# A change to a kernel

A Trainium2 kernel in Tile for eight cores. Each change is traced through the code before it is run; then its result is given, and at the end why.

## The reference

~~~python
import numpy as np
import jax
import jax.numpy as jnp
def _softmax(x, axis=-1):
    return jax.nn.softmax(x, axis=axis)
def _gelu(x):
    return jax.nn.gelu(x, approximate=True)
def _silu(x):
    return jax.nn.silu(x)
def _sigmoid(x):
    return jax.nn.sigmoid(x)
def _layernorm(x, axis=-1, eps=1e-05):
    m = jnp.mean(x, axis=axis, keepdims=True)
    v = jnp.var(x, axis=axis, keepdims=True)
    return (x - m) / jnp.sqrt(v + eps)
def _scatter_add(tgt, idx, src, axis=0):
    return tgt.at[idx].add(src)
def _segment_sum(src, seg, n):
    return jax.ops.segment_sum(src, seg, n)
kernel_name = 'mk_rec_standalone_d1_rec_r8_53cfa7'
def setup_float32(seed: int=0):
    np.random.seed(seed)
    _w = jnp.asarray
    def _rec_inputs():
        import jax
        import jax.numpy as jnp
        _rk = jax.random.key(0)
        r_x = -0.000392918 + 0.999932 * jax.random.normal(jax.random.fold_in(_rk, 1), (2048, 32, 64), jnp.float32)
        return r_x
    r_x = _rec_inputs()
    def _L0_rec_setup():
        import jax, jax.numpy as jnp
        import numpy as np
        BATCH = 1024
        NUM_FIELDS = 32
        EMBED_DIM = 64
        NUM_IX = NUM_FIELDS * (NUM_FIELDS - 1) // 2
        key = jax.random.key(0)
        kx, kk = jax.random.split(key)
        x = jax.random.normal(kx, (BATCH, NUM_FIELDS, EMBED_DIM), dtype=jnp.float32)
        fan = EMBED_DIM + EMBED_DIM
        limit = float(np.sqrt(6.0 / fan))
        kernel = jax.random.uniform(kk, (EMBED_DIM, NUM_IX, EMBED_DIM), dtype=jnp.float32, minval=-limit, maxval=limit)
        return {'x': x, 'kernel': kernel}
    _L0_rec_all = _L0_rec_setup()
    _L0_rec_in = {k: v for k, v in _L0_rec_all.items() if k in ('kernel',)}
    del _L0_rec_all
    return {'r_x': r_x, 'L0_rec_kernel': _L0_rec_in['kernel']}
def reference_float32(r_x, L0_rec_kernel):
    import jax
    import jax.numpy as jnp
    def _L0_rec_ref(x, kernel):
        import jax, jax.numpy as jnp
        import numpy as np
        BATCH = 1024
        NUM_FIELDS = 32
        EMBED_DIM = 64
        NUM_IX = NUM_FIELDS * (NUM_FIELDS - 1) // 2
        num_fields = x.shape[1]
        row, col = np.triu_indices(num_fields, k=1)
        p = x[:, row]
        q = x[:, col]
        out = jnp.einsum('bni,oni,bno->bn', p, kernel, q)
        return out
    y = _L0_rec_ref(r_x, L0_rec_kernel)
    return y
_drawn_inputs = setup_float32
def setup_float32(seed=0):
    import zlib
    import numpy as np
    out = dict(_drawn_inputs(seed))
    spreads = {}
    factors = {}
    for name, (base, spread) in spreads.items():
        noise = np.random.default_rng([zlib.crc32(name.encode()), seed]).standard_normal(out[name].shape)
        drawn = base * np.exp(spread * noise) if base else spread * noise
        out[name] = jnp.asarray(drawn.astype(out[name].dtype))
    for name, factor in factors.items():
        out[name] = (out[name] * factor).astype(out[name].dtype)
    return out
def setup_inputs():
    return {k: jnp.asarray(v).astype(jnp.bfloat16) for k, v in setup_float32(0).items()}
def reference(**inputs):
    out = reference_float32(**{k: v.astype(jnp.float32) for k, v in inputs.items()})
    return jax.tree.map(lambda v: v.astype(jnp.bfloat16), out)
~~~

## The kernel

This version passes the check below.

~~~python
import ml_dtypes
import numpy as np
import concourse.bass as bass
import concourse.tile as tile
from concourse import mybir
F, E, B = 32, 64, 256
NIX = F * (F - 1) // 2
BF = mybir.dt.bfloat16
FP = mybir.dt.float32
def n0(r):
    return r * (F - 1) - r * (r - 1) // 2
def nof(r, c):
    return n0(r) + c - r - 1
CHUNKS = [(6, 15), (0, 5)]
def input_shard_spec():
    return {"r_x": (("core_a", "core_b", "hbm"), None, None)}
def chunk_plan(klo, khi):
    groups = []
    half = [[(k, c) for k in range(khi, klo - 1, -1) for c in range(17 + h * 0 + k - (15 - k) * (1 - h), 17 + k + h * (15 - k))] for h in (0, 1)]
    assert len(half[0]) == len(half[1])
    for i in range(0, len(half[0]), 2):
        groups.append([[("p", k, c) for k, c in half[h][i:i + 2]] for h in (0, 1)])
    diag = [("d", d, None) for d in range(khi // 2, klo // 2 - 1, -1)]
    for i in range(0, len(diag), 4):
        g = diag[i:i + 4]
        m = (len(g) + 1) // 2
        groups.append([g[:m], g[m:]])
    nlo, nhi = n0(2 * klo), n0(2 * khi + 2)
    slots = {}
    s = 0
    perm = {}
    for g in groups:
        for j in range(2):
            for h in range(2):
                if j < len(g[h]):
                    it = g[h][j]
                    slots[it] = s
                    for p in range(2):
                        if it[0] == "p":
                            n = nof(2 * it[1] + p, it[2])
                        else:
                            n = nof(4 * it[1] + 2 * p, 4 * it[1] + 2 * p + 1)
                        u, q, m = s // 128, s % 2, (s % 128) // 2
                        perm[(p, u, q * 64 + m)] = n - nlo
                    s += 1
    return groups, slots, s, perm, nlo, nhi
def kernel(tc, ins, outs):
    nc = tc.nc
    x, kern = ins["r_x"], ins["L0_rec_kernel"]
    out = outs[0]
    plans = [chunk_plan(*c) for c in CHUNKS]
    xf = x[:, :, :].rearrange("b f e -> b (f e)")
    kf = kern[:, :, :]
    with tc.sbuf_pool(name="const", bufs=1) as cp, tc.sbuf_pool(name="work", bufs=4) as wp, tc.psum_pool(name="acc", bufs=1) as accp, tc.psum_pool(name="mm", bufs=3) as mmp:
        xa = cp.tile([128, 16, B], BF, name="xa")
        xb = cp.tile([128, 16, B], BF, name="xb")
        xd = cp.tile([128, 8, B], BF, name="xd")
        sel = cp.tile([128, 127], BF, name="sel")
        nc.vector.memset(sel[:], 0.0)
        nc.vector.memset(sel[:, 63:64], 1.0)
        nc.sync.dma_start_transpose(xa[:], xf)
        nc.sync.dma_start(xb[0:64], xa[64:128])
        nc.sync.dma_start(xb[64:128], xa[0:64])
        nc.sync.dma_start(xd[0:64], xa[0:64, 0:16:2, :])
        nc.sync.dma_start(xd[64:128], xa[0:64, 1:16:2, :])
        kts = {}
        for k in range(15, -1, -1):
            ln = 16 - k
            nh = 2 if k < 15 else 1
            kt = cp.tile([128, 2 if k < 15 else 1, ln, E], BF, name=f"kt{k}")
            kts[k] = kt
            st = n0(2 * k)
            D = n0(2 * k + 1) - 1 - st
            for h in range(nh):
                o = st + h * (15 - k)
                for p in range(2 if k < 15 else 1):
                    nc.sync.dma_start(kt[h * 64:h * 64 + 64, p], kf[:, o + p * D:o + p * D + ln, :])
        perms = []
        for ci, (groups, slots, ns, perm, nlo, nhi) in enumerate(plans):
            nu = (ns + 127) // 128
            a = np.zeros((128, 2, nu, nhi - nlo), np.float32)
            for (p, u, s), n in perm.items():
                a[s, p, u, n] = 1.0
            t = nc.inline_tensor(a.astype(ml_dtypes.bfloat16).reshape(128, -1), name=f"permt{ci}")
            pt = cp.tile([128, 2, nu, nhi - nlo], BF, name=f"perm{ci}")
            nc.sync.dma_start(pt[:].rearrange("p a b c -> p (a b c)"), t[:, :])
            perms.append(pt)
        mine = cp.tile([128, 2, NIX], BF, name="mine")
        every = cp.tile([128, 8, 2 * NIX], BF, name="every")
        gi = 0
        for ci, (groups, slots, ns, perm, nlo, nhi) in enumerate(plans):
            nu = (ns + 127) // 128
            acc = [accp.tile([128, 2, B], FP, name=f"acc{p}") for p in range(2)]
            started = set()
            for g in groups:
                gi += 1
                nj = len(g[0])
                tp = mmp.tile([128, 2, 2, B], FP, name="tp")
                pr = wp.tile([128, 2, 2, B], BF, name="pr")
                for j in range(nj):
                    for p in range(2):
                        for h in range(2):
                            if j >= len(g[h]):
                                continue
                            kind, k, c = g[h][j]
                            dst = tp[p * 64:p * 64 + 64, h, j, :]
                            if kind == "p":
                                hs = h * 64
                                sl = c - (2 * k + 1) - h * (15 - k)
                                lhs = kts[k][hs:hs + 64, p, sl, :]
                                xs = xa if c % 2 == h else xb
                                rhs = xs[hs:hs + 64, c // 2, :]
                            else:
                                kk = 2 * k + p
                                lhs = kts[kk][0:64, 0, 0, :]
                                rhs = xb[0:64, kk, :]
                            nc.tensor.matmul(dst, lhs, rhs, start=True, stop=True, skip_group_check=True)
                if g[0][0][0] == "p":
                    ks = [g[0][j][1] for j in range(nj)]
                    src, kk = xa, ks
                else:
                    src, kk = xd, None
                staged = gi % 5 != 0
                if staged:
                    st = wp.tile([128, 2, 2, B], BF, name="st")
                    if len(g[1]) == nj:
                        nc.scalar.copy(st[:, :, 0:nj, :], tp[:, :, 0:nj, :])
                    else:
                        for h in range(2):
                            if g[h]:
                                nc.scalar.copy(st[:, h, 0:len(g[h]), :], tp[:, h, 0:len(g[h]), :])
                    inp = st
                else:
                    inp = tp
                for h in range(2) if kk is None or (nj == 2 and kk[0] != kk[1]) else [None]:
                    if kk is not None and h is None:
                        pa = xa[:, kk[0]:kk[0] + 1, :].unsqueeze(1).to_broadcast([128, 2, nj, B])
                        nc.vector.tensor_tensor(pr[:, :, 0:nj, :], inp[:, :, 0:nj, :], pa, op=mybir.AluOpType.mult)
                    elif kk is not None:
                        pa = xa[:, kk[h]:kk[h] + 1, :].to_broadcast([128, 2, B])
                        nc.vector.tensor_tensor(pr[:, :, h, :], inp[:, :, h, :], pa, op=mybir.AluOpType.mult)
                    else:
                        for j in range(len(g[h])):
                            d = g[h][j][1]
                            nc.vector.tensor_tensor(pr[:, h, j, :], inp[:, h, j, :], xd[:, d, :], op=mybir.AluOpType.mult)
                for j in range(nj):
                    for h in range(2):
                        if j >= len(g[h]):
                            continue
                        s = slots[g[h][j]]
                        u, q, m = s // 128, s % 2, (s % 128) // 2
                        for p in range(2):
                            nc.tensor.matmul(acc[p][q * 64:q * 64 + 64, u, :], sel[p * 64:p * 64 + 64, 63 - m:127 - m], pr[p * 64:p * 64 + 64, h, j, :],
                                             start=(p, q) not in started, stop=s >= ns - 2, skip_group_check=True)
                            started.add((p, q))
            accs = wp.tile([128, 2, 2, B], BF, name="accs")
            for p in range(2):
                nc.scalar.copy(accs[:, p, 0:nu, :], acc[p][:, 0:nu, :])
            op = mmp.tile([128, 2, 512], FP, name="tp")
            for bt in range(2):
                i = 0
                for p in range(2):
                    for u in range(nu):
                        nc.tensor.matmul(op[:, bt, 0:nhi - nlo], accs[:, p, u, bt * 128:bt * 128 + 128], perms[ci][:, p, u, :], start=i == 0, stop=i == 2 * nu - 1)
                        i += 1
                nc.vector.tensor_copy(mine[:, bt, nlo:nhi], op[:, bt, 0:nhi - nlo])
        with tc.collective(replica_groups=[list(range(8))], shared_outs=[every[:]], sems=1) as cc:
            (recv,) = cc.sems
            inc = cc.remote_dma_broadcast_einops(every[:], mine[:].rearrange("p a b -> p (a b)"), remote_sem=recv, repeat="R p f -> S p R f")
            cc.wait_inc(recv, inc, acquire=[every[:]])
        nc.sync.dma_start(out=out[:, :].rearrange("(r t p) n -> p r t n", r=8, t=2, p=128), in_=every[:].rearrange("p r (t n) -> p r t n", t=2))
~~~

## The check

Each version is built for the chip and then run in the instruction-level simulator with its race detector on. The run must end, and the outputs must be finite and agree with the reference within bounds. A version can fail by a data race, a semaphore race, a deadlock, NaN or inf, wrong values, a read of memory that it has not written, or a refusal by the build. The simulator fills memory that was never written with NaN and refuses most reads of bytes that still belong to an earlier tile. Tile gives a tile its slot at its first write; tiles of one tag take their slots in the order in which the code first writes them, while other ready work may be reordered; a deadlock over slots is found when the kernel is built. The race detector takes semaphore waits and drains, with what follows from them, as order. Queue order serves between TensorE's matmuls and transposes, except in the row-tile case below; on another engine it does not order a compute instruction's write after an earlier compute instruction's read, whatever the distance. It also counts as data races, when nothing orders them, two engines on one PSUM bank and 32-partition quadrant, reads included; two matmuls from different row tiles of one tiling mode into one bank and quadrant; and two Pool instructions in which different Q7 cores both read or both write the same 16 partitions, the cores being counted from each operand's start partition. A wait on an engine's compute instruction covers its earlier compute instructions. Most reads of SBUF or PSUM bytes last written under another tensor's name are refused, padding included.

## Change 1, to the kernel above

~~~diff
--- before.py
+++ after.py
@@ -3,169 +3,271 @@
 import concourse.bass as bass
 import concourse.tile as tile
 from concourse import mybir
+from concourse.masks import make_identity
+from concourse.replica_groups import get_cc_xor_peer_info
 F, E, B = 32, 64, 256
 NIX = F * (F - 1) // 2
 BF = mybir.dt.bfloat16
 FP = mybir.dt.float32
+MUL = mybir.AluOpType.mult
+ET = mybir.EngineType
+CHUNKS = [(4, 11), (0, 3), (12, 15)]
+LAG = 4
+HOLD = 3
+DIRECT = 13 / 62
 def n0(r):
     return r * (F - 1) - r * (r - 1) // 2
 def nof(r, c):
     return n0(r) + c - r - 1
-CHUNKS = [(6, 15), (0, 5)]
 def input_shard_spec():
     return {"r_x": (("core_a", "core_b", "hbm"), None, None)}
-def chunk_plan(klo, khi):
+class Group:
+    def __init__(self, ci):
+        self.ci = ci
+        self.cells = {}
+        self.diag = False
+def plan_chunk(ci, klo, khi):
     groups = []
-    half = [[(k, c) for k in range(khi, klo - 1, -1) for c in range(17 + h * 0 + k - (15 - k) * (1 - h), 17 + k + h * (15 - k))] for h in (0, 1)]
-    assert len(half[0]) == len(half[1])
-    for i in range(0, len(half[0]), 2):
-        groups.append([[("p", k, c) for k, c in half[h][i:i + 2]] for h in (0, 1)])
-    diag = [("d", d, None) for d in range(khi // 2, klo // 2 - 1, -1)]
-    for i in range(0, len(diag), 4):
-        g = diag[i:i + 4]
-        m = (len(g) + 1) // 2
-        groups.append([g[:m], g[m:]])
+    flat = [(k, j) for k in range(khi, klo - 1, -1) for j in range(1, 16 - k)]
+    for i in range(0, len(flat), 2):
+        g = Group(ci)
+        a, b = flat[i], flat[i + 1]
+        if b[0] < a[0]:
+            a, b = b, a
+        for jj, (k, j) in enumerate((a, b)):
+            for h in range(2):
+                g.cells[(h, jj)] = ("p", k, 2 * k + 2 * j + h)
+        groups.append(g)
+    dlo, dhi = klo // 2, khi // 2
+    g = Group(ci)
+    g.diag = True
+    for i, d in enumerate(range(dlo, dhi + 1)):
+        g.cells[(i // 2, i % 2)] = ("d", d, None)
+    groups.append(g)
     nlo, nhi = n0(2 * klo), n0(2 * khi + 2)
-    slots = {}
-    s = 0
-    perm = {}
+    slots, perm, s = {}, {}, 0
     for g in groups:
         for j in range(2):
             for h in range(2):
-                if j < len(g[h]):
-                    it = g[h][j]
-                    slots[it] = s
-                    for p in range(2):
-                        if it[0] == "p":
-                            n = nof(2 * it[1] + p, it[2])
-                        else:
-                            n = nof(4 * it[1] + 2 * p, 4 * it[1] + 2 * p + 1)
-                        u, q, m = s // 128, s % 2, (s % 128) // 2
-                        perm[(p, u, q * 64 + m)] = n - nlo
-                    s += 1
+                it = g.cells.get((h, j))
+                if it is None:
+                    continue
+                slots[it] = s
+                for p in range(2):
+                    if it[0] == "p":
+                        n = nof(2 * it[1] + p, it[2])
+                    else:
+                        n = nof(4 * it[1] + 2 * p, 4 * it[1] + 2 * p + 1)
+                    perm[(p, (s % 2) * 64 + s // 2)] = n - nlo
+                s += 1
+    assert s <= 128
     return groups, slots, s, perm, nlo, nhi
 def kernel(tc, ins, outs):
     nc = tc.nc
     x, kern = ins["r_x"], ins["L0_rec_kernel"]
     out = outs[0]
-    plans = [chunk_plan(*c) for c in CHUNKS]
-    xf = x[:, :, :].rearrange("b f e -> b (f e)")
-    kf = kern[:, :, :]
-    with tc.sbuf_pool(name="const", bufs=1) as cp, tc.sbuf_pool(name="work", bufs=4) as wp, tc.psum_pool(name="acc", bufs=1) as accp, tc.psum_pool(name="mm", bufs=3) as mmp:
+    plans = [plan_chunk(ci, *c) for ci, c in enumerate(CHUNKS)]
+    xf = x[:, :, :].rearrange("(t p) f e -> t p (f e)", p=128)
+    kap = kern[:, :, :]
+    with tc.sbuf_pool(name="const", bufs=1) as cp, tc.sbuf_pool(name="stp", bufs=4) as stp, tc.sbuf_pool(name="prp", bufs=LAG + HOLD + 3) as prp, tc.sbuf_pool(name="misc", bufs=2) as mp, tc.psum_pool(name="acc", bufs=1) as accp, tc.psum_pool(name="mms", bufs=2) as mms, tc.psum_pool(name="mmd", bufs=1) as mmd:
         xa = cp.tile([128, 16, B], BF, name="xa")
-        xb = cp.tile([128, 16, B], BF, name="xb")
         xd = cp.tile([128, 8, B], BF, name="xd")
         sel = cp.tile([128, 127], BF, name="sel")
+        ident = cp.tile([128, 128], BF, name="ident")
+        xn = [[cp.tile([128, 1024], BF, name=f"xn{hi}{t}") for t in range(2)] for hi in range(2)]
+        make_identity(nc, ident[:])
         nc.vector.memset(sel[:], 0.0)
         nc.vector.memset(sel[:, 63:64], 1.0)
-        nc.sync.dma_start_transpose(xa[:], xf)
-        nc.sync.dma_start(xb[0:64], xa[64:128])
-        nc.sync.dma_start(xb[64:128], xa[0:64])
-        nc.sync.dma_start(xd[0:64], xa[0:64, 0:16:2, :])
-        nc.sync.dma_start(xd[64:128], xa[0:64, 1:16:2, :])
         kts = {}
-        for k in range(15, -1, -1):
-            ln = 16 - k
-            nh = 2 if k < 15 else 1
-            kt = cp.tile([128, 2 if k < 15 else 1, ln, E], BF, name=f"kt{k}")
-            kts[k] = kt
-            st = n0(2 * k)
-            D = n0(2 * k + 1) - 1 - st
-            for h in range(nh):
-                o = st + h * (15 - k)
-                for p in range(2 if k < 15 else 1):
-                    nc.sync.dma_start(kt[h * 64:h * 64 + 64, p], kf[:, o + p * D:o + p * D + ln, :])
-        perms = []
-        for ci, (groups, slots, ns, perm, nlo, nhi) in enumerate(plans):
-            nu = (ns + 127) // 128
-            a = np.zeros((128, 2, nu, nhi - nlo), np.float32)
-            for (p, u, s), n in perm.items():
-                a[s, p, u, n] = 1.0
+        def load_x(hi, t, eng):
+            eng.dma_start(xn[hi][t][:], xf[t, :, hi * 1024:(hi + 1) * 1024])
+        def load_k(klo, khi):
+            nlo, nhi = n0(2 * klo), n0(2 * khi + 2)
+            kt = cp.tile([128, nhi - nlo, E], BF, name=f"kt{klo}")
+            for k in range(klo, khi + 1):
+                kts[k] = (kt, nlo)
+            src = bass.AP(kap.tensor, kap.offset + nlo * E, [[0, 2], [NIX * E, 64], [1, (nhi - nlo) * E]])
+            nc.sync.dma_start(kt[:].rearrange("p n e -> p (n e)"), src)
+        def kw(r, c, h):
+            kt, nlo = kts[r // 2]
+            return kt[h * 64:h * 64 + 64, nof(r, c) - nlo, :]
+        load_x(1, 0, nc.sync)
+        load_x(1, 1, nc.scalar)
+        load_k(11, 11)
+        load_k(10, 10)
+        load_k(9, 9)
+        load_x(0, 0, nc.sync)
+        load_x(0, 1, nc.sync)
+        load_k(8, 8)
+        load_k(6, 7)
+        load_k(4, 5)
+        for k in (3, 2, 1, 0):
+            load_k(k, k)
+        load_k(12, 15)
+        def load_xd(lo):
+            a = lo * 8
+            nc.sync.dma_start(xd[0:64, a // 2:a // 2 + 4, :], xa[0:64, a:a + 8:2, :])
+            nc.sync.dma_start(xd[64:128, a // 2:a // 2 + 4, :], xa[0:64, a + 1:a + 8:2, :])
+        perms = [cp.tile([128, 2, p[5] - p[4]], BF, name=f"perm{ci}") for ci, p in enumerate(plans)]
+        def load_perm(ci):
+            _, _, _, perm, nlo, nhi = plans[ci]
+            a = np.zeros((128, 2, nhi - nlo), np.float32)
+            for (p, s), n in perm.items():
+                a[s, p, n] = 1.0
             t = nc.inline_tensor(a.astype(ml_dtypes.bfloat16).reshape(128, -1), name=f"permt{ci}")
-            pt = cp.tile([128, 2, nu, nhi - nlo], BF, name=f"perm{ci}")
-            nc.sync.dma_start(pt[:].rearrange("p a b c -> p (a b c)"), t[:, :])
-            perms.append(pt)
-        mine = cp.tile([128, 2, NIX], BF, name="mine")
-        every = cp.tile([128, 8, 2 * NIX], BF, name="every")
-        gi = 0
-        for ci, (groups, slots, ns, perm, nlo, nhi) in enumerate(plans):
-            nu = (ns + 127) // 128
-            acc = [accp.tile([128, 2, B], FP, name=f"acc{p}") for p in range(2)]
-            started = set()
-            for g in groups:
-                gi += 1
-                nj = len(g[0])
-                tp = mmp.tile([128, 2, 2, B], FP, name="tp")
-                pr = wp.tile([128, 2, 2, B], BF, name="pr")
-                for j in range(nj):
+            nc.sync.dma_start(perms[ci][:].rearrange("p a c -> p (a c)"), t[:, :])
+        for ci in range(len(CHUNKS)):
+            load_perm(ci)
+        mine = [cp.tile([128, 2, p[5] - p[4]], BF, name=f"mine{ci}") for ci, p in enumerate(plans)]
+        every = [cp.tile([128, 8, 2, p[5] - p[4]], BF, name=f"every{ci}") for ci, p in enumerate(plans)]
+        def transposes(hi, k0, nk):
+            tp = mms.tile([128, nk, B], BF, name="tps")
+            for t in range(2):
+                for k in range(nk):
+                    nc.tensor.transpose(tp[:, k, t * 128:t * 128 + 128], xn[hi][t][:, (k0 + k - 8 * hi) * 128:(k0 + k - 8 * hi + 1) * 128], ident[:])
+            for i, k in enumerate(range(nk - 2, -1, -2)):
+                eng = nc.vector.tensor_copy if i % 2 else nc.scalar.copy
+                eng(xa[:, k0 + k:k0 + k + 2, :], tp[:, k:k + 2, :])
+        groups = [g for p in plans for g in p[0]]
+        ng = len(groups)
+        acc = {}
+        started = set()
+        def direct(gi):
+            g = groups[gi]
+            if g.diag:
+                return False
+            return int((gi + 1) * DIRECT + 0.5) > int(gi * DIRECT + 0.5)
+        prod, src = {}, {}
+        def mm1(gi):
+            g = groups[gi]
+            pool, nm = (mmd, "tpd") if direct(gi) else (mms, "tps")
+            tp = pool.tile([128, 2, 2, B], FP, name=nm)
+            src[gi] = tp
+            for j in range(2):
+                for p in range(2):
+                    for h in range(2):
+                        it = g.cells.get((h, j))
+                        if it is None:
+                            continue
+                        dst = tp[p * 64:p * 64 + 64, h, j, :]
+                        if it[0] == "p":
+                            _, k, c = it
+                            hs = h * 64
+                            lhs = kw(2 * k + p, c, h)
+                            rhs = xa[hs:hs + 64, c // 2, :]
+                        else:
+                            kk = 2 * it[1] + p
+                            lhs = kw(2 * kk, 2 * kk + 1, 1)
+                            rhs = xa[64:128, kk, :]
+                        nc.tensor.matmul(dst, lhs, rhs, start=True, stop=True, skip_group_check=True)
+        def partner(g):
+            if g.diag:
+                d = [it[1] for it in g.cells.values()]
+                return xd[:, d[0]:d[0] + len(d), :]
+            k0, k1 = g.cells[(0, 0)][1], g.cells[(0, 1)][1]
+            ap = xa[:, k0:k0 + 1, :] if k0 == k1 else xa[:, k0:k1 + 1, :]
+            if k0 == k1:
+                ap = ap.to_broadcast([128, 2, B])
+            return ap.unsqueeze(1).to_broadcast([128, 2, 2, B])
+        def view(g, t):
+            if g.diag:
+                return t[:].rearrange("p h j b -> p (h j) b")[:, 0:len(g.cells), :]
+            return t[:]
+        def stage(gi):
+            g = groups[gi]
+            if not direct(gi):
+                st = stp.tile([128, 2, 2, B], BF, name="st")
+                nc.scalar.copy(view(g, st), view(g, src[gi]))
+                src[gi] = st
+        def mult(gi):
+            g = groups[gi]
+            pr = prp.tile([128, 2, 2, B], BF, name="pr")
+            nc.vector.tensor_tensor(view(g, pr), view(g, src[gi]), partner(g), op=MUL)
+            prod[gi] = pr
+        def red(gi):
+            g = groups[gi]
+            ci = g.ci
+            _, slots, ns, _, _, _ = plans[ci]
+            if ci not in acc:
+                acc[ci] = [accp.tile([128, 2, B], FP, name=f"acc{p}") for p in range(2)]
+            for j in range(2):
+                for h in range(2):
+                    it = g.cells.get((h, j))
+                    if it is None:
+                        continue
+                    s = slots[it]
+                    q, m = s % 2, s // 2
                     for p in range(2):
-                        for h in range(2):
-                            if j >= len(g[h]):
-                                continue
-                            kind, k, c = g[h][j]
-                            dst = tp[p * 64:p * 64 + 64, h, j, :]
-                            if kind == "p":
-                                hs = h * 64
-                                sl = c - (2 * k + 1) - h * (15 - k)
-                                lhs = kts[k][hs:hs + 64, p, sl, :]
-                                xs = xa if c % 2 == h else xb
-                                rhs = xs[hs:hs + 64, c // 2, :]
-                            else:
-                                kk = 2 * k + p
-                                lhs = kts[kk][0:64, 0, 0, :]
-                                rhs = xb[0:64, kk, :]
-                            nc.tensor.matmul(dst, lhs, rhs, start=True, stop=True, skip_group_check=True)
-                if g[0][0][0] == "p":
-                    ks = [g[0][j][1] for j in range(nj)]
-                    src, kk = xa, ks
-                else:
-                    src, kk = xd, None
-                staged = gi % 5 != 0
-                if staged:
-                    st = wp.tile([128, 2, 2, B], BF, name="st")
-                    if len(g[1]) == nj:
-                        nc.scalar.copy(st[:, :, 0:nj, :], tp[:, :, 0:nj, :])
+                        nc.tensor.matmul(acc[ci][p][q * 64:q * 64 + 64, 0, :], sel[p * 64:p * 64 + 64, 63 - m:127 - m], prod[gi][p * 64:p * 64 + 64, h, j, :],
+                                         start=(ci, p, q) not in started, stop=s >= ns - 2, skip_group_check=True)
+                        started.add((ci, p, q))
+        accs = {}
+        def acc_out(ci):
+            a = mp.tile([128, 2, B], BF, name="accs")
+            accs[ci] = a
+            nc.scalar.copy(a[:, 0, :], acc[ci][0][:, 0, :])
+            nc.vector.tensor_copy(a[:, 1, :], acc[ci][1][:, 0, :])
+        def perm_out(ci):
+            w = plans[ci][5] - plans[ci][4]
+            for t in range(2):
+                o = acc[ci][t][:, 1, 0:w]
+                for p in range(2):
+                    nc.tensor.matmul(o, accs[ci][:, p, t * 128:t * 128 + 128], perms[ci][:, p, :], start=p == 0, stop=p == 1, skip_group_check=True)
+                eng = nc.vector.tensor_copy if t else nc.scalar.copy
+                eng(mine[ci][:, t, :], o)
+        with tc.manual_schedule(engines={ET.PE, ET.Activation, ET.DVE}):
+            transposes(1, 8, 8)
+            load_xd(1)
+            nextred = 0
+            blocked_until = 0
+            todo = {}
+            step = 0
+            while nextred < ng:
+                if step == 4:
+                    transposes(0, 4, 4)
+                if step == 14:
+                    transposes(0, 0, 4)
+                    load_xd(0)
+                if step < ng:
+                    mm1(step)
+                    stage(step)
+                for f in todo.pop(step, []):
+                    f()
+                if 0 <= step - 1 < ng:
+                    mult(step - 1)
+                cnt = 0
+                while cnt < 2 and nextred < ng and (nextred <= step - LAG) and step >= blocked_until and nextred < step:
+                    gi = nextred
+                    red(gi)
+                    nextred += 1
+                    cnt += 1
+                    if gi + 1 == ng or groups[gi + 1].ci != groups[gi].ci:
+                        ci = groups[gi].ci
+                        acc_out(ci)
+                        if gi + 1 == ng:
+                            perm_out(ci)
+                        else:
+                            todo.setdefault(step + 1, []).append(lambda ci=ci: perm_out(ci))
+                            blocked_until = step + HOLD
+                        break
+                step += 1
+        def oview(ci, r):
+            nlo, nhi = plans[ci][4], plans[ci][5]
+            return out[r * B:(r + 1) * B, nlo:nhi].rearrange("(t p) n -> p t n", p=128)
+        with tc.collective(replica_groups=[list(range(8))], shared_outs=[e[:] for e in every], sems=len(CHUNKS)) as cc:
+            cc.wait_entry_barrier(synchronizes=[])
+            for arm in tc.SwitchCoreId([ET.Pool, ET.SP], n=256):
+                rank = arm.logical % 8
+                node = arm.node_id_4
+                infos = [get_cc_xor_peer_info(arm.logical % 128 ^ r, r, node_id_4=node) if r else None for r in range(8)]
+                for ci in range(len(CHUNKS)):
+                    if rank:
+                        i = get_cc_xor_peer_info(arm.logical % 128, rank, node_id_4=node)
+                        cc.remote_dma(every[ci][:, rank], mine[ci][:], remote_sem=cc.sems[ci], pid=i.peer_pid, routing_id=i.peer_routing_id, dma_engine_mask=i.peer_dma_mask)
                     else:
-                        for h in range(2):
-                            if g[h]:
-                                nc.scalar.copy(st[:, h, 0:len(g[h]), :], tp[:, h, 0:len(g[h]), :])
-                    inp = st
-                else:
-                    inp = tp
-                for h in range(2) if kk is None or (nj == 2 and kk[0] != kk[1]) else [None]:
-                    if kk is not None and h is None:
-                        pa = xa[:, kk[0]:kk[0] + 1, :].unsqueeze(1).to_broadcast([128, 2, nj, B])
-                        nc.vector.tensor_tensor(pr[:, :, 0:nj, :], inp[:, :, 0:nj, :], pa, op=mybir.AluOpType.mult)
-                    elif kk is not None:
-                        pa = xa[:, kk[h]:kk[h] + 1, :].to_broadcast([128, 2, B])
-                        nc.vector.tensor_tensor(pr[:, :, h, :], inp[:, :, h, :], pa, op=mybir.AluOpType.mult)
-                    else:
-                        for j in range(len(g[h])):
-                            d = g[h][j][1]
-                            nc.vector.tensor_tensor(pr[:, h, j, :], inp[:, h, j, :], xd[:, d, :], op=mybir.AluOpType.mult)
-                for j in range(nj):
-                    for h in range(2):
-                        if j >= len(g[h]):
-                            continue
-                        s = slots[g[h][j]]
-                        u, q, m = s // 128, s % 2, (s % 128) // 2
-                        for p in range(2):
-                            nc.tensor.matmul(acc[p][q * 64:q * 64 + 64, u, :], sel[p * 64:p * 64 + 64, 63 - m:127 - m], pr[p * 64:p * 64 + 64, h, j, :],
-                                             start=(p, q) not in started, stop=s >= ns - 2, skip_group_check=True)
-                            started.add((p, q))
-            accs = wp.tile([128, 2, 2, B], BF, name="accs")
-            for p in range(2):
-                nc.scalar.copy(accs[:, p, 0:nu, :], acc[p][:, 0:nu, :])
-            op = mmp.tile([128, 2, 512], FP, name="tp")
-            for bt in range(2):
-                i = 0
-                for p in range(2):
-                    for u in range(nu):
-                        nc.tensor.matmul(op[:, bt, 0:nhi - nlo], accs[:, p, u, bt * 128:bt * 128 + 128], perms[ci][:, p, u, :], start=i == 0, stop=i == 2 * nu - 1)
-                        i += 1
-                nc.vector.tensor_copy(mine[:, bt, nlo:nhi], op[:, bt, 0:nhi - nlo])
-        with tc.collective(replica_groups=[list(range(8))], shared_outs=[every[:]], sems=1) as cc:
-            (recv,) = cc.sems
-            inc = cc.remote_dma_broadcast_einops(every[:], mine[:].rearrange("p a b -> p (a b)"), remote_sem=recv, repeat="R p f -> S p R f")
-            cc.wait_inc(recv, inc, acquire=[every[:]])
-        nc.sync.dma_start(out=out[:, :].rearrange("(r t p) n -> p r t n", r=8, t=2, p=128), in_=every[:].rearrange("p r (t n) -> p r t n", t=2))
+                        tot = sum(bin(i.peer_dma_mask).count("1") for i in infos if i)
+                        nc.sync.dma_start(oview(ci, 0), mine[ci][:])
+                        cc.wait_inc(cc.sems[ci], tot, acquire=[every[ci][:]])
+                        nlo, nhi = plans[ci][4], plans[ci][5]
+                        for t in range(2):
+                            nc.sync.dma_start(out[B:, nlo:nhi].rearrange("(r t p) n -> t p r n", p=128, t=2)[t], every[ci][:, 1:, t, :])
~~~

### Trace

1. Hunks, in order.
- Imports and constants: `CHUNKS` becomes (4,11), (0,3), (12,15); LAG 4, HOLD 3, DIRECT 13/62.
- `plan_chunk`: new cells and slots, with one acc plane per chunk.
- Pools: `stp` 4, `prp` 10, `misc` 2, PSUM `acc` 1, `mms` 2, `mmd` 1.
- Loads: `xb` and the DMA transpose go; `xn`, `ident` and PE transposes come. `kt` is loaded through a hand-built DRAM pattern that duplicates it over both halves.
- `mm1`, `stage`, `mult`, `red`, `acc_out` and `perm_out` run under `manual_schedule`.
- Collective: the broadcast becomes a gather to rank 0, with three semaphores, three `every` tiles and per-core arms.

2. Coverage. In chunk (4,11) `flat` has 11+10+...+4 = 60 entries, so 30 groups, 120 slots and 4 diagonals: 124. Chunk (0,3) has 15+14+13+12 = 54 entries: 108+2 = 110 slots. Chunk (12,15) has 3+2+1 = 6 entries: 12+2 = 14. All counts are even, so `flat[i + 1]` exists, and `assert s <= 128` holds. There are 31+28+4 = 63 groups. `c = 2k+2j+h` runs 2k+2..31, and the diagonal supplies (2k,2k+1): every pair occurs once. Column ranges are 220..468, 0..220 and 468..496, tiling 0..496.

3. Arithmetic. `kw` gives K[o, n, i] with o on partitions, so mm1 yields the sum over o of K·x_c, on partitions p*64+i. `xa[hs:hs + 64, c // 2, :]` holds field c, because c%2 = h. The partner `xa[:, k]` has field 2k above and 2k+1 below, matching row 2k+p. For unequal k the swap puts the lower first and adjacent k differ by one: `xa[:, k0:k1 + 1, :]` has two planes in j order, as in (13,14).
The diagonal uses `xa[64:128, kk]`, field 2kk+1, with `kw(2 * kk, 2 * kk + 1, 1)`, also on partitions 64..127. The partner xd[:, d] holds fields 4d and 4d+2, agreeing with kk = 2d+p. Slot s goes to row (s%2)*64+s//2; `sel[..., 63 - m:127 - m]` puts its one at m. `perm` uses the same row. Values agree.

4. PSUM size. acc0 and acc1: 2*256*4 = 2048 B, one bank each, 2. `tps`: 4096 B, 2 banks times 2 slots, 4. `tpd`: 2 banks. Total 8 of 8. The 8-plane bf16 transpose tile is 8*256*2 = 4096 B, and so fits the tag. `o` is at most 248 columns in the second 256-column half.

5. Do different row tiles meet in one bank? In mm1 the row tile is h and `tp[..., h, j, :]` puts h in its own bank. A diagonal group writes one or two banks, all from row tile 64. In `red`, row tile p writes only acc[p]. perm_out uses 128 rows on acc[0] then acc[1], after acc_out has been waited on through `accs`. When a slot changes from row tile 0 to row tile 64, the earlier tile's release waits for the ACT or DVE read, which waited for the matmuls. Closed by the tile release.

6. Two readers of one bank: in `transposes(1, 8, 8)` ACT copies planes 6..7 and DVE planes 4..5, both in bank 1. The Trainium skill's PSUM page counts colliding reads of two engines as an error. Both read one Tile tensor, and Tile serializes same-bank accesses of two engines within a tensor. Likewise perm_out's matmul into acc[0]'s second half against ACT's read of its first half. Closed.

7. Accumulation bits. First use per (ci, p, q) sets start; q=0 covers quadrants 0,1 and q=1 covers 2,3, so neither start clears the other. perm_out's start clears bits over the bank, but the first half is already evacuated and no longer accumulates. The next chunk starts afresh. All 64 rows per q are written, zeros included, so `acc_out` reads nothing unwritten.

8. First writes before reads. Groups 0..10 have k = 11..8 (4+5+6+7 = 22 entries), needing planes 8..15, written by `transposes(1, 8, 8)`. Group 11 is the first with k=7; planes 4..7 come at step 4. Group 31 is the first with k=3; planes 0..3 come at step 14. Group 30's diagonals read xd 2..5: 4..7 from load_xd(1), 2..3 from load_xd(0) at step 14, multiplied at step 31. Closed.

9. Slots under the fixed order. `tps` is freed by stage in the same step, or by the transpose copies just after. `tpd` is freed by mult one step later, and direct groups are 4 or 5 apart: no clash with bufs=1. `st` lives about one step. `pr`: at step s mult(s-1) precedes red(s-4), so 4 live. At the first boundary red(30) occurs at step 34; perm_out at 35; blocked until 37. At step 37 mult(36) is written with 31..36 live: 6 of 10. Two reds per step then catch up.

10. acc reuse: red(31) at step 37 writes the new acc0 after perm_out at step 35 read the old one, so the release precedes in every engine's order. The second boundary is alike: the loop still has four groups to reduce, so its `todo` runs before exit. The last chunk calls perm_out directly. No slot cycle.

11. Legality. Each DVE multiply has at most one PSUM input. Transposes write the input dtype, bf16. `load_k` reads a DRAM pattern [2,64,len] into a [128,len] tile: equal element counts, and the zero step is on a source, which the Trainium skill's DMA page allows. Whether the builder wants equal ranks is not printed. Space: kt 63,488 B, pr 20,480, every 15,872 and the rest about 35 KiB, far below 208 KiB.

12. Collective. Rank r≠0 sends `mine[ci]` to logical^r, which is rank 0, slot `every[ci][:, rank]`: seven distinct destinations per ci. Rank 0 waits cc.sems[ci] for the popcount of all seven senders' masks, one semaphore per ci, so no increment can serve another wait. Whether one remote DMA adds exactly the popcount is the library's convention, not printed. Senders wait only for the entry barrier and their own data: no circular wait.

13. Reads at rank 0: `every[ci][:, 1:, t, :]` excludes the unwritten slot 0; rows 0..255 come from `mine`. Row order (r t p) agrees with xf's "(t p)". Output regions are disjoint. Ranks 1..7 never write `out`, where formerly each core wrote all of it. If `out` is compared on every core this fails; the printed lines do not say which core's copy is read, so it cannot be settled as a fault.

14. Weighing. No race, slot cycle, unwritten read or index error was met in the traced compute. Residual risks are the output on rank 0 alone, the increment count and the [2,64,len] load. The riskiest new access is rank 0's read of `every`, closed by `cc.wait_inc(cc.sems[ci], tot, acquire=[every[ci][:]])`. The forecast is a pass.

Verdict before the run: it passes the check (chance of passing: 76 in 100).

### Result

The version passed the check.

## Why change 1 passed

A near version read memory that it had not written, or went out of bounds:

~~~text
concourse.bass_interp.WorkerFailure: Worker process crashed during simulation: 1 (exit code 1), 2 (exit code 1), 3 (exit code 1), 4 (exit code 1), 5 (exit code 1), 6 (exit code 1), 7 (exit code 1), 8 (exit code 1)
Worker 1 raised RuntimeError: Attempt to read data for sbuf tensor perm0_155 (id: 25) accessed memory that's uninitialized
(The other workers' errors are in this exception's `raised`, and on stderr.)
~~~

From that version to this one:

~~~diff
--- before.py
+++ after.py
@@ -117,4 +117,6 @@
             t = nc.inline_tensor(a.astype(ml_dtypes.bfloat16).reshape(128, -1), name=f"permt{ci}")
             nc.sync.dma_start(perms[ci][:].rearrange("p a c -> p (a c)"), t[:, :])
+        for ci in range(len(CHUNKS)):
+            load_perm(ci)
         mine = [cp.tile([128, 2, p[5] - p[4]], BF, name=f"mine{ci}") for ci, p in enumerate(plans)]
         every = [cp.tile([128, 8, 2, p[5] - p[4]], BF, name=f"every{ci}") for ci, p in enumerate(plans)]
@@ -250,7 +252,4 @@
                         break
                 step += 1
-        load_perm(0)
-        load_perm(1)
-        load_perm(2)
         def oview(ci, r):
             nlo, nhi = plans[ci][4], plans[ci][5]
~~~

The place that could most easily break is the supply of `perms`, which the permutation matmuls in `perm_out` read as `perms[ci][:, p, :]`. `perms` only names the tiles; the single writer is the `nc.sync.dma_start` inside `load_perm(ci)`.

The passing version calls it in `for ci in range(len(CHUNKS)): load_perm(ci)`, before `tc.manual_schedule` opens. All three writes are therefore in the program before any `perm_out`, and Tile makes each matmul wait for the DMA.

The near version made those calls only after the step loop. Each `perm_out` then came earlier in the program than its load. A dependency is drawn from accesses in code order, so the later load could not serve the earlier read; at most it had to follow it. The message names `perm0_155` as uninitialized; the reader is likely the first `perm_out(0)` matmul, emitted at step 35.

The rule, that most reads of never-written memory are refused, comes from the check and the message. That Tile draws dependencies from access history comes from its description.

On the receiving side, `cc.wait_inc(cc.sems[ci], tot, acquire=[every[ci][:]])` halts no engine. It makes rank 0's later reads of `every[ci]` wait for the count, which is enough here.

The trace in hindsight. The forecast was right, but no step decided the point the near run exposes: step 8 checks `xa` and `xd` and never asks who writes `perms`. Step 14's "No race, slot cycle, unwritten read" thus rested on an incomplete list.

Step 9 is false in "direct groups are 4 or 5 apart". The choice that would fall on group 30 is refused because that group is diagonal, so direct groups run 26 then 35, a gap of 9. The slot conclusion stands.

Step 12's "Rank 0 waits" is false as an executed wait: `wait_inc` declares a count, and later accesses to the acquired buffer wait.

Steps 11, 12 and 13 left open the `[2,64,len]` load, the popcount total and output on rank 0 alone. The result settles all three for this check, not for a chip.

To carry over. When a change moves loads into helper functions beside a hand-ordered schedule, find each helper's call, not its definition, and check that it precedes in code order the first instruction reading that tile.
